# A change to a kernel

A Trainium2 kernel in raw Bass. Each change is traced through the code before it is run; then its result is given, and at the end why.

## The inputs

From the reference program:

~~~python
kernel_name = 'mk_prb_d1_jaxref_r8_2d1c0c'
~~~

The reference program's inputs, by name, type and shape:

~~~text
L0_attn_x: float32 [32, 256, 128]
L0_attn_wq: float32 [16, 128, 8]
L0_attn_bq: float32 [16, 1, 8]
L0_attn_wk: float32 [16, 128, 8]
L0_attn_bk: float32 [16, 1, 8]
L0_attn_wv: float32 [16, 128, 8]
L0_attn_bv: float32 [16, 1, 8]
L0_attn_wo: float32 [128, 128]
L0_attn_bo: float32 [128]
L0_ffn_W_r: float32 [128, 128]
L0_ffn_W_k: float32 [128, 128]
L0_ffn_W_v: float32 [128, 128]
L0_ffn_mu_r: float32 [128]
L0_ffn_mu_k: float32 [128]
~~~

## The kernel

This version passes the check below.

~~~python
from contextlib import ExitStack
import concourse.bass as bass
from concourse import mybir
F32 = mybir.dt.float32
BF16 = mybir.dt.bfloat16
ALU = mybir.AluOpType
ACT = mybir.ActivationFunctionType
AX_X = mybir.AxisListType.X
P = 128
B, S, D = 32, 256, 128
H = 16
E = D // H
ST = S // P
SCALE = float(E) ** -0.5
EPS = 1e-5
G = 4
NG = H // G
SW = 32
VW = SW // 2
MW = VW + E + 1
Q_PARTS = "hhhmlm"
K_PARTS = "mlhhhm"
TERMS = len(Q_PARTS)
KS = TERMS * E
RG = P // 2
KE = KS + 3
Q_SLOTS = {"h": (0, 3, 1), "m": (3, 6, 2), "l": (4, 5, 1)}
K_SLOTS = {"h": (2, 5, 1), "m": (0, 6, 5), "l": (1, 2, 1)}
SPILLS = 5
HALF = H // 2
PR = HALF // 2
W_Q, W_K, W_V, W_O, W_R, W_KK, W_VV = range(7)
C_BQ, C_BK, C_BV, C_MUR, C_MUK = range(5)
T_FIRST, T_LAST = -4, B
TURN = 4
LOOP = (1, 7)
LEAD = 2
WARM = 9
def rows_of(u):
    return u // HALF, (u % HALF) // 2, u % 2
def split_attention_ffn_kernel(nc, x, weights, columns, bo, out):
    assert all(Q_PARTS[i] == p for p, s in Q_SLOTS.items() for i in range(*s))
    assert all(K_PARTS[i] == p for p, s in K_SLOTS.items() for i in range(*s))
    spill = nc.dram_tensor("spill", [2, 2, TERMS, P, S], BF16, kind="Internal").ap()
    with ExitStack() as ctx:
        def sb(name, shape, dt=F32):
            return ctx.enter_context(nc.sbuf_tensor(name, shape, dt))
        def psum(name, shape, dt=F32):
            return ctx.enter_context(nc.psum_tensor(name, shape, dt))
        def sem(name):
            return ctx.enter_context(nc.semaphore(name))
        w = sb("w", [P, 7, D])
        col = sb("col", [P, 5])
        bo_all = sb("bo_all", [P, D])
        ident = sb("ident", [P, P])
        ident16 = sb("ident16", [P, P], BF16)
        x_in = [sb(f"x_in{i}", [P, ST, D]) for i in range(TURN)]
        stats = sb("stats", [P, ST, 6])
        moments = sb("moments", [P, ST, 2])
        var_eps = sb("var_eps", [P, ST])
        minus_half = sb("minus_half", [P, ST])
        rstd = sb("rstd", [P, ST])
        scratch = sb("scratch", [P, ST])
        xn = sb("xn", [P, ST, D])
        xn_t = [sb(f"xn_t{i}", [P, 1 + S]) for i in range(TURN)]
        qk_h = sb("qk_h", [P, 2, S], BF16)
        qk_rest = sb("qk_rest", [P, 2, S])
        qk_m = sb("qk_m", [P, 2, S], BF16)
        qk_l = sb("qk_l", [P, 2, S], BF16)
        ops = [sb(f"ops{i}", [P, 2, 2, PR, S], BF16) for i in range(2)]
        neg_max = [sb(f"neg_max{i}", [P, ST, 2, PR]) for i in range(2)]
        max_rest = [sb(f"max_rest{i}", [P, ST, 2, PR]) for i in range(2)]
        zeros = sb("zeros", [P, ST, 2, PR])
        max_parts = [sb(f"max_parts{i}", [P, ST, 2, 3, PR], BF16) for i in range(2)]
        shift = [sb(f"shift{i}", [2 * 3 * PR, S], BF16) for i in range(2)]
        probs = [sb(f"probs{i}", [P, G, ST, S]) for i in range(2)]
        val = [sb(f"val{i}", [P, ST, H // 2, 3, VW]) for i in range(2)]
        mixed = sb("mixed", [P, 2, S])
        inv_den = sb("inv_den", [P, ST * H])
        att = sb("att", [P, ST * H, E])
        att_t = sb("att_t", [P, S])
        dx = sb("dx", [P, S])
        mixed_x = [sb(f"mixed_x{i}", [P, 2, S]) for i in range(2)]
        gate = sb("gate", [P, ST * D])
        act_r = sb("act_r", [P, S])
        act_sq = sb("act_sq", [P, S])
        ffn = sb("ffn", [P, ST * D])
        x_bo = [sb(f"x_bo{i}", [P, ST, D]) for i in range(TURN)]
        rest = [sb(f"rest{i}", [P, ST * D]) for i in range(2)]
        y = [sb(f"y{i}", [P, ST * D]) for i in range(2)]
        bank_max = [psum(f"bank_max{i}", [P, ST, S]) for i in range(2)]
        bank_exp = [psum(f"bank_exp{i}", [P, ST, S]) for i in range(2)]
        bank_val = psum("bank_val", [P, 2, S])
        misc_a, misc_b, misc_c = (psum(f"misc_{i}", [P, 2 * S]) for i in "abc")
        shift_bank = misc_c[0:2 * 3 * PR, 0:S // 2].bitcast(BF16)
        weights_in = sem("weights_in")
        ident_zero, ident_made, consts_made = sem("ident_zero"), sem("ident_made"), sem("consts_made")
        k_filled = [sem(f"k_filled{i}") for i in range(2)]
        val_made = sem("val_made")
        x_in_done = [sem(f"x_in_done{i}") for i in range(TURN)]
        stats_done, moments_done, var_done, rstd_done = (sem("stats_done"), sem("moments_done"), sem("var_done"),
                                                         sem("rstd_done"))
        tables_in = sem("tables_in")
        xn_done, xn_t_psum, xn_t_done = sem("xn_done"), sem("xn_t_psum"), sem("xn_t_done")
        qk_psum = [sem(f"{a}_psum") for a in "qk"]
        h_done = [sem(f"{a}_h_done") for a in "qk"]
        qk_rest_done = [sem(f"{a}_rest_done") for a in "qk"]
        m_done, l_done = sem("m_done"), sem("l_done")
        spill_done = sem("spill_done")
        ops_in = [sem(f"ops_in{i}") for i in range(2)]
        max_scores = [sem(f"max_scores{u}") for u in range(H)]
        max_done = [sem(f"max_done{u}") for u in range(H)]
        max_h = [sem(f"max_h{i}") for i in range(2)]
        max_rest1 = [sem(f"max_rest1_{i}") for i in range(2)]
        max_m = [sem(f"max_m{i}") for i in range(2)]
        max_split = [sem(f"max_split{i}") for i in range(2)]
        shift_psum = [sem(f"shift_psum{i}") for i in range(2)]
        shift_done = [sem(f"shift_done{i}") for i in range(2)]
        shift_in = [sem(f"shift_in{i}") for i in range(2)]
        exp_scores = [sem(f"exp_scores{u}") for u in range(H)]
        exp_done = [sem(f"exp_done{u}") for u in range(H)]
        val_psum, val_done = sem("val_psum"), sem("val_done")
        mix_psum = [sem(f"mix_psum{g}") for g in range(NG)]
        mixed_done, tokens_psum = sem("mixed_done"), sem("tokens_psum")
        inv_done, att_done = sem("inv_done"), sem("att_done")
        att_t_psum, att_t_done, wo_psum = sem("att_t_psum"), sem("att_t_done"), sem("wo_psum")
        dx_done, mu_dx_done, mix_tokens_done = sem("dx_done"), sem("mu_dx_done"), sem("mix_tokens_done")
        hidden_psum, gate_psum, act_r_done, gate_done = (sem("hidden_psum"), sem("gate_psum"), sem("act_r_done"),
                                                         sem("gate_done"))
        act_sq_done, ffn_psum, ffn_done = sem("act_sq_done"), sem("ffn_psum"), sem("ffn_done")
        x_bo_done, rest_done, y_done = sem("x_bo_done"), sem("rest_done"), sem("y_done")
        out_done = [sem(f"out_done{i}") for i in range(2)]
        N_WEIGHT_DMAS = 3
        def after(eng, semaphore, count):
            if not isinstance(count, int) or count > 0:
                eng.wait_ge(semaphore, count)
        def steps(eng, step, transfers=()):
            def straight(t):
                def n(d):
                    return min(t + d + 1, B)
                step(t, t % TURN, n, lambda d, m: 16 * m * n(d), lambda d: 16 * min((t + d) // 2 + 1, B // 2),
                     lambda d: 16 * min((t + d) // TURN + 1, B // TURN), lambda d: 0 <= t + d < B)
            for t in range(T_FIRST, TURN * LOOP[0]):
                straight(t)
            with eng.Fori(*LOOP) as k:
                done = {j: eng.compute_val(k * TURN + (j + 1)) for j in range(-3, TURN + 5)}
                transferred = {(j, m): eng.compute_val(k * (16 * m * TURN) + 16 * m * (j + 1))
                               for m in transfers for j in range(-1, TURN + 2)}
                pair = {j: eng.compute_val(k * (8 * TURN) + 16 * (j + 1)) for j in range(-2, TURN // 2 + 2)}
                quad = {j: eng.compute_val(k * 16 + 16 * (j + 1)) for j in range(0, 3)}
                for c in range(TURN):
                    step(k * TURN + c, c, lambda d, c=c: done[c + d], lambda d, m, c=c: transferred[c + d, m],
                         lambda d, c=c: pair[(c + d) // 2], lambda d, c=c: quad[(c + d) // TURN], lambda d: True)
            for t in range(TURN * LOOP[1], T_LAST + 1):
                straight(t)
        x_dram = x.rearrange("b (n p) d -> b p n d", p=P)
        out_dram = out.rearrange("b (n p) d -> b p n d", p=P)
        block = ctx.enter_context(nc.Block())
        @block.sync
        def _(sp):
            def load_x(b, parity):
                return sp.dma_start(x_in[parity][:, :, :], x_dram[b]).then_inc(x_in_done[parity], 16)
            load_x(0, 0)
            sp.dma_start(w[:, :, :], weights).then_inc(weights_in, 16)
            sp.dma_start(col[:, :], columns).then_inc(weights_in, 16)
            sp.dma_start(bo_all[:, :], bo.partition_broadcast(P)).then_inc(weights_in, 16)
            for b in range(1, TURN):
                load_x(b, b)
            def load_ops(half, p, spilled, before):
                after(sp, spill_done, spilled)
                after(sp, ops_in[half], before)
                for r in range(2):
                    src = spill[p].rearrange("a s (e g pr) c -> g (s e) a (pr c)", e=E, pr=PR)[2 * half + r]
                    sp.dma_start(ops[p][RG * r:RG * r + KS, half], src).then_inc(ops_in[half], 16)
            def load_shift(half, p, count, before):
                after(sp, shift_done[half], count)
                after(sp, shift_in[half], before)
                for r in range(2):
                    sp.dma_start(ops[p][RG * r + KS:RG * r + KE, half, 0],
                                 shift[half][3 * PR * r:3 * PR * (r + 1), :]).then_inc(shift_in[half], 16)
            def spill_l(p, n):
                slots = (Q_SLOTS["l"][0], TERMS + K_SLOTS["l"][0])
                sp.wait_ge(l_done, n(2))
                dst = spill[p].rearrange("a s p c -> (a s) p c")[slots[0]:slots[1] + 1:slots[1] - slots[0]]
                sp.dma_start(dst.rearrange("a p c -> p a c"), qk_l[:, :, :]).then_inc(spill_done, 16)
            def spill_part(p, part, tile, made, n):
                for a, slots in enumerate((Q_SLOTS[part], K_SLOTS[part])):
                    sp.wait_ge(made[a], n(2))
                    dst = spill[p, a, slots[0]:slots[1]:slots[2]].rearrange("s p c -> p s c")
                    src = tile[:, a, :].unsqueeze(1).broadcast_to([P, len(range(*slots)), S])
                    sp.dma_start(dst, src).then_inc(spill_done, 16)
            def step(t, c, n, moved, paired, quad, live):
                p = c % 2
                if live(4) and live(0):
                    sp.wait_ge(x_bo_done, n(0))
                    sp.wait_ge(xn_done, n(0))
                    load_x(t + 4, c)
                if live(1):
                    after(sp, exp_scores[H - 1], n(-1))
                    load_ops(1, 1 - p, moved(1, SPILLS), moved(0, 2))
                if live(2):
                    after(sp, ops_in[0], moved(0, 2))
                    after(sp, ops_in[1], moved(0, 2))
                    after(sp, spill_done, moved(1, SPILLS))
                    spill_part(p, "h", qk_h, h_done, n)
                if live(0):
                    load_shift(1, p, n(0), moved(-1, 2))
                if live(2):
                    spill_part(p, "m", qk_m, (m_done, m_done), n)
                    spill_l(p, n)
                    after(sp, exp_scores[HALF - 1], n(0))
                    if not live(0):
                        sp.wait_ge(k_filled[p], 1)
                    load_ops(0, p, moved(2, SPILLS), moved(1, 2))
                if live(1):
                    load_shift(0, 1 - p, n(1), moved(0, 2))
                if live(-1):
                    sp.wait_ge(y_done, n(-1))
                    sp.dma_start(out_dram[t - 1], y[1 - p][:, :].rearrange("p (n d) -> p n d", n=ST)).then_inc(
                        out_done[1 - p], 16)
            steps(sp, step, (2, SPILLS))
            for i in range(2):
                sp.wait_ge(out_done[i], 16 * (B // 2))
        @block.gpsimd
        def _(pool):
            nc.gpsimd.memset(ident[:, :], 0.0).then_inc(ident_zero, 1)
            pool.wait_ge(ident_zero, 1)
            nc.gpsimd.affine_select(out=ident[:, :], in_=ident[:, :], compare_op=ALU.not_equal, fill=1.0, base=0,
                                    pattern=[[-1, P]], channel_multiplier=1).then_inc(ident_made, 1)
            nc.gpsimd.memset(ops[1][:, :, 1, :, :], 1.0).then_inc(k_filled[1], 1)
            pool.wait_ge(consts_made, 1)
            def split_max(half, count, before):
                m, zero = neg_max[half], zeros[:, :, :, :]
                part = [max_parts[half][:, :, :, j, :] for j in range(3)]
                last_unit = HALF * (half + 1) - 1
                after(pool, max_done[last_unit], count)
                after(pool, shift_psum[half], before)
                nc.gpsimd.tensor_tensor(part[0], m[:, :, :, :], zero, ALU.add).then_inc(max_h[half], 1)
                pool.wait_ge(max_h[half], count)
                nc.gpsimd.tensor_tensor(max_rest[half][:, :, :, :], m[:, :, :, :], part[0],
                                        ALU.subtract).then_inc(max_rest1[half], 1)
                pool.wait_ge(max_rest1[half], count)
                nc.gpsimd.tensor_tensor(part[1], max_rest[half][:, :, :, :], zero, ALU.add).then_inc(max_m[half], 1)
                pool.wait_ge(max_m[half], count)
                nc.gpsimd.tensor_tensor(part[2], max_rest[half][:, :, :, :], part[1],
                                        ALU.subtract).then_inc(max_split[half], 1)
            def step(t, c, n, moved, paired, quad, live):
                p = c % 2
                if live(3) and live(2):
                    pool.wait_ge(rstd_done, n(3))
                    after(pool, xn_t_psum, n(2))
                if live(2):
                    if not live(1):
                        pool.wait_ge(weights_in, 16 * N_WEIGHT_DMAS)
                    after(pool, rest_done, n(-2))
                    nc.gpsimd.tensor_tensor(x_bo[(c + 2) % TURN][:, :, :], x_in[(c + 2) % TURN][:, :, :],
                                            bo_all[:, :].unsqueeze(1).broadcast_to([P, ST, D]),
                                            ALU.add).then_inc(x_bo_done, 1)
                if live(3) and live(2):
                    for i in range(ST):
                        last = nc.gpsimd.tensor_scalar(xn[:, i, :], x_in[(c + 3) % TURN][:, i, :], moments[:, i, 0:1],
                                                       rstd[:, i:i + 1], ALU.subtract, ALU.mult)
                    last.then_inc(xn_done, 1)
                if live(2):
                    pool.wait_ge(qk_rest_done[0], n(2))
                    pool.wait_ge(qk_rest_done[1], n(2))
                    after(pool, spill_done, moved(1, SPILLS))
                if live(0):
                    pool.wait_ge(act_r_done, n(0))
                    after(pool, ffn_psum, n(-1))
                    nc.gpsimd.tensor_tensor(act_sq[:, :], act_r[:, :], act_r[:, :], ALU.mult).then_inc(act_sq_done, 1)
                if live(2) and live(1):
                    nc.gpsimd.tensor_copy(qk_m[:, :, :], qk_rest[:, :, :]).then_inc(m_done, 1)
                    pool.wait_ge(m_done, n(2))
                    nc.gpsimd.tensor_tensor(qk_l[:, :, :], qk_rest[:, :, :], qk_m[:, :, :],
                                            ALU.subtract).then_inc(l_done, 1)
                if live(-1):
                    pool.wait_ge(ffn_done, n(-1))
                    after(pool, y_done, n(-3))
                    pool.wait_ge(x_bo_done, n(-1))
                    nc.gpsimd.tensor_tensor(rest[1 - p][:, :], ffn[:, :],
                                            x_bo[(c - 1) % TURN][:, :, :].rearrange("p n d -> p (n d)"),
                                            ALU.add).then_inc(rest_done, 1)
                if live(1):
                    split_max(0, n(1), n(0))
                if live(2):
                    src = xn_t[(c + 2) % TURN]
                    prev, cur = src[:, 0:S], src[:, 1:1 + S]
                    mix = mixed_x[p]
                    pool.wait_ge(xn_t_done, n(2))
                    after(pool, mu_dx_done, n(1))
                    nc.gpsimd.tensor_tensor(dx[:, :], cur, prev, ALU.subtract).then_inc(dx_done, 1)
                    pool.wait_ge(dx_done, n(2))
                    after(pool, gate_psum, n(0))
                    nc.gpsimd.tensor_tensor(mix[:, :, :], dx[:, :].unsqueeze(1).broadcast_to([P, 2, S]),
                                            col[:, C_MUR:C_MUK + 1].unsqueeze(2).broadcast_to([P, 2, S]),
                                            ALU.mult).then_inc(mu_dx_done, 1)
                    pool.wait_ge(mu_dx_done, n(2))
                    nc.gpsimd.tensor_tensor(mix[:, :, :], mix[:, :, :], prev.unsqueeze(1).broadcast_to([P, 2, S]),
                                            ALU.add).then_inc(mix_tokens_done, 1)
                if live(4):
                    pool.wait_ge(var_done, n(4))
                    after(pool, xn_done, n(3))
                    nc.gpsimd.tensor_tensor(rstd[:, :], var_eps[:, :], minus_half[:, :], ALU.pow).then_inc(rstd_done, 1)
                if live(1):
                    split_max(1, n(1), n(0))
            steps(pool, step, (SPILLS,))
        @block.scalar
        def _(act):
            act.wait_ge(consts_made, 1)
            nc.scalar.activation(scratch[:, :], minus_half[:, :], ACT.Exp).then_inc(tables_in, 1)
            act.wait_ge(weights_in, 16 * N_WEIGHT_DMAS)
            def move_shift(half, count, before):
                act.wait_ge(shift_psum[half], count)
                after(act, shift_in[half], before)
                nc.scalar.copy(shift[half][:, :], shift_bank).then_inc(shift_done[half], 1)
            def move_qk(a, bank, n, moved):
                act.wait_ge(qk_psum[a], n(2))
                after(act, qk_rest_done[a], n(1))
                if a == 0:
                    after(act, spill_done, moved(1, SPILLS))
                nc.scalar.activation(qk_h[:, a, :], bank[:, 0:S], ACT.Identity,
                                     bias=col[:, C_BQ + a:C_BQ + a + 1]).then_inc(h_done[a], 1)
            def step(t, c, n, moved, paired, quad, live):
                p = c % 2
                if live(2):
                    move_qk(0, misc_c, n, moved)
                    move_qk(1, misc_b, n, moved)
                if live(0):
                    act.wait_ge(hidden_psum, n(0))
                    after(act, act_sq_done, n(-1))
                    nc.scalar.activation(act_r[:, :], misc_a[:, 0:S], ACT.Relu).then_inc(act_r_done, 1)
                for u in range(H):
                    if live(0):
                        g = u // G
                        act.wait_ge(exp_scores[u], n(0))
                        if u % G == 0:
                            after(act, mix_psum[(g - 2) % NG], n(0) if g >= 2 else n(-1))
                        nc.scalar.activation(probs[g % 2][:, u % G, :, :], bank_exp[u % 2][:, :, :], ACT.Exp,
                                             scale=SCALE).then_inc(exp_done[u], 1)
                    if u == 1 and live(0):
                        move_shift(1, n(0), moved(-1, 2))
                    if u == 1 and live(-1):
                        act.wait_ge(mix_psum[NG - 1], n(-1))
                        nc.scalar.copy(mixed[:, :, :], bank_val[:, :, :]).then_inc(mixed_done, 1)
                    if u == 3 and live(0):
                        act.wait_ge(gate_psum, n(0))
                        after(act, ffn_done, n(-1))
                        nc.scalar.activation(gate[:, :], misc_a[:, 0:S], ACT.Tanh, scale=0.5).then_inc(gate_done, 1)
                    if u == 7 and live(3):
                        act.wait_ge(xn_t_psum, n(3))
                        nc.scalar.copy(xn_t[(c + 3) % TURN][:, 1:1 + S], misc_c[:, 0:S]).then_inc(xn_t_done, 1)
                    if u == 7 and live(-1):
                        act.wait_ge(att_t_psum, n(-1))
                        after(act, wo_psum, n(-2))
                        nc.scalar.activation(att_t[:, :], misc_b[:, 0:S], ACT.Identity,
                                             bias=col[:, C_BV:C_BV + 1]).then_inc(att_t_done, 1)
                    if u == 9 and live(1):
                        move_shift(0, n(1), moved(0, 2))
                    if u == 11 and live(1):
                        act.wait_ge(val_psum, n(1))
                        if not live(0):
                            act.wait_ge(val_made, 1)
                        nc.scalar.copy(val[1 - p][:, :, :, 0:3:2, 0:E].rearrange("p n k s e -> p (n k) s e"),
                                       misc_b[:, 0:S].rearrange("p (k s e) -> p k s e", s=2, e=E)).then_inc(
                            val_done, 1)
            steps(act, step, (2, SPILLS))
        @block.vector
        def _(dve):
            for i in range(TURN):
                nc.vector.memset(xn_t[i][:, 0:1], 0.0)
            nc.vector.memset(zeros[:, :, :, :], 0.0)
            nc.vector.memset(minus_half[:, :], -0.5).then_inc(consts_made, 1)
            nc.vector.memset(bank_val[:, :, :], 0.0)
            nc.vector.memset(ops[0][:, :, 1, :, :], 1.0).then_inc(k_filled[0], 1)
            def fill_constants():
                nc.vector.tensor_scalar(w[:, W_VV, :], w[:, W_VV, :], 0.5, None, ALU.mult)
                nc.vector.tensor_copy(ident16[:, :], ident[:, :]).then_inc(consts_made, 1)
                for i in range(2):
                    blocks = val[i][:, :, :, :, :].rearrange("p n k b w -> p (n k) b w")
                    nc.vector.memset(blocks[:, :, :, 0:E], 0.0)
                    nc.vector.memset(blocks[:, :, :, E + 1:VW], 0.0)
                    nc.vector.memset(blocks[:, :, 1, E:E + 1], 0.0)
                    last = nc.vector.memset(blocks[:, :, 0:3:2, E:E + 1], 1.0)
                last.then_inc(val_made, 1)
            def take_high(a, bank, count, before):
                dve.wait_ge(h_done[a], count)
                after(dve, l_done, before)
                nc.vector.scalar_tensor_tensor(out=qk_rest[:, a, :], in0=bank[:, 0:S],
                                               scalar=col[:, C_BQ + a:C_BQ + a + 1], in1=qk_h[:, a, :],
                                               op0=ALU.add, op1=ALU.subtract).then_inc(qk_rest_done[a], 1)
            def normalise_first():
                dve.wait_ge(rstd_done, 1)
                for i in range(ST):
                    last = nc.vector.tensor_scalar(xn[:, i, :], x_in[0][:, i, :], moments[:, i, 0:1],
                                                   rstd[:, i:i + 1], ALU.subtract, ALU.mult)
                last.then_inc(xn_done, 1)
            def split_first():
                dve.wait_ge(qk_rest_done[0], 1)
                dve.wait_ge(qk_rest_done[1], 1)
                nc.vector.tensor_copy(qk_m[:, :, :], qk_rest[:, :, :]).then_inc(m_done, 1)
                dve.wait_ge(m_done, 1)
                nc.vector.tensor_tensor(qk_l[:, :, :], qk_rest[:, :, :], qk_m[:, :, :], ALU.subtract).then_inc(l_done, 1)
            by_head = misc_b[:, :].rearrange("p (k w) -> p k w", w=VW)
            def step(t, c, n, moved, paired, quad, live):
                p = c % 2
                for u in range(H):
                    v, ahead = (u + LEAD) % H, 1 + (u + LEAD) // H
                    if u == 11 and live(4):
                        dve.wait_ge(stats_done, n(4))
                        after(dve, xn_done, n(3))
                    if live(ahead):
                        hf, pr, r = rows_of(v ^ 1)
                        dve.wait_ge(max_scores[v], n(ahead))
                        if v % HALF == 0:
                            after(dve, max_split[hf], n(ahead - 1))
                        nc.vector.tensor_reduce(out=neg_max[hf][:, :, r, pr], in_=bank_max[v % 2][:, :, :], axis=AX_X,
                                                op=ALU.max, negate=True).then_inc(max_done[v], 1)
                    if u == 1 and live(2):
                        take_high(1, misc_b, n(2), n(1))
                        if not live(1):
                            split_first()
                    if u == 5 and live(-1):
                        dve.wait_ge(tokens_psum, n(-1))
                        nc.vector.reciprocal(inv_den[:, :], by_head[:, :, E]).then_inc(inv_done, 1)
                        dve.wait_ge(inv_done, n(-1))
                        after(dve, att_t_psum, n(-2))
                        nc.vector.tensor_tensor(att[:, :, :], by_head[:, :, 0:E],
                                                inv_den[:, :].unsqueeze(2).broadcast_to([P, ST * H, E]),
                                                ALU.mult).then_inc(att_done, 1)
                    if u == 7 and live(4):
                        dve.wait_ge(x_in_done[c], quad(4))
                        for i in range(ST):
                            last = nc.vector.bn_stats(stats[:, i, :], x_in[c][:, i, :])
                        last.then_inc(stats_done, 1)
                    if u == 9 and live(0):
                        dve.wait_ge(ffn_psum, n(0))
                        dve.wait_ge(gate_done, n(0))
                        after(dve, rest_done, n(-1))
                        nc.vector.scalar_tensor_tensor(out=ffn[:, :], in0=gate[:, :], scalar=1.0,
                                                       in1=misc_a[:, 0:S], op0=ALU.add,
                                                       op1=ALU.mult).then_inc(ffn_done, 1)
                    if u == 11 and live(4):
                        for i in range(ST):
                            last = nc.vector.bn_aggr(moments[:, i, :], stats[:, i, :])
                        last.then_inc(moments_done, 1)
                        dve.wait_ge(moments_done, n(4))
                        after(dve, rstd_done, n(3))
                        nc.vector.tensor_scalar(var_eps[:, :], moments[:, :, 1], EPS, None,
                                                ALU.add).then_inc(var_done, 1)
                        if not live(3):
                            normalise_first()
                    if u == 11 and live(3) and not live(2):
                        dve.wait_ge(weights_in, 16 * N_WEIGHT_DMAS)
                        dve.wait_ge(ident_made, 1)
                        fill_constants()
                    if u == 13 and live(-1):
                        dve.wait_ge(wo_psum, n(-1))
                        dve.wait_ge(rest_done, n(-1))
                        after(dve, out_done[1 - p], paired(-3))
                        nc.vector.tensor_tensor(y[1 - p][:, :], misc_a[:, 0:S], rest[1 - p][:, :],
                                                ALU.add).then_inc(y_done, 1)
                    if u == 15 and live(3):
                        take_high(0, misc_c, n(3), n(2))
            steps(dve, step, (SPILLS,))
        @block.tensor
        def _(pe):
            pe.wait_ge(ident_made, 1)
            for _ in range(WARM):
                nc.tensor.matmul(misc_a[:, 0:P], ident[:, :], ident[:, :], start=True, stop=True)
            def mix_values(g, count, before, parity):
                pe.wait_ge(exp_done[G * g + G - 1], count)
                if g == 0:
                    pe.wait_ge(val_done, count)
                    after(pe, mixed_done, before)
                fresh = g % 2 == 0
                for i in range(ST):
                    for j in range(G):
                        weights = val[parity][:, i, G * (g // 2) + j].rearrange("p b w -> p (b w)")
                        last = nc.tensor.matmul(bank_val[SW * j:SW * j + MW, g // 2, :],
                                                weights[:, 0:MW] if fresh else weights[:, VW:VW + MW],
                                                probs[g % 2][:, j, i, :], start=(fresh and i == 0),
                                                stop=(not fresh and i == ST - 1))
                last.then_inc(mix_psum[g], 1)
            def transpose_shift(half):
                for st in range(ST):
                    last = nc.tensor.transpose(shift_bank[:, st * P:(st + 1) * P],
                                               max_parts[half][:, st].rearrange("p r j k -> p (r j k)"),
                                               ident16[:, :])
                last.then_inc(shift_psum[half], 1)
            def project(c, n, live):
                moving = xn_t[(c + 3) % TURN][:, 1:1 + S]
                pe.wait_ge(xn_t_done, n(3))
                after(pe, shift_done[0], n(1))
                after(pe, qk_rest_done[0], n(2))
                if not live(2):
                    pe.wait_ge(weights_in, 16 * N_WEIGHT_DMAS)
                nc.tensor.matmul(misc_c[:, 0:S], w[:, W_Q, :], moving, start=True,
                                 stop=True).then_inc(qk_psum[0], 1)
                after(pe, val_done, n(1))
                after(pe, qk_rest_done[1], n(2))
                nc.tensor.matmul(misc_b[:, 0:S], w[:, W_K, :], moving, start=True,
                                 stop=True).then_inc(qk_psum[1], 1)
            def step(t, c, n, moved, paired, quad, live):
                p = c % 2
                for u in range(H):
                    hf, pr, r = rows_of(u)
                    v, ahead = (u + LEAD) % H, 1 + (u + LEAD) // H
                    max_hf, max_pr, _ = rows_of(v)
                    if live(0):
                        if u % HALF == 0:
                            pe.wait_ge(shift_in[hf], moved(0, 2))
                        after(pe, exp_done[(u - 2) % H], n(0) if u >= 2 else n(-1))
                    if u == HALF and live(2) and not live(1):
                        project(c, n, live)
                    if live(ahead):
                        if v % HALF == 0:
                            pe.wait_ge(ops_in[max_hf], moved(ahead, 2))
                        after(pe, max_done[(v - 2) % H], n(ahead) if v >= 2 else n(ahead - 1))
                    for i in range(ST):
                        if live(0):
                            rows = slice(RG * r, RG * r + KE)
                            exp_mm = nc.tensor.matmul(bank_exp[r][:, i, :], ops[p][rows, hf, 1, pr, i * P:(i + 1) * P],
                                                      ops[p][rows, hf, 0, pr, :], start=True, stop=True)
                        if live(ahead) and not live(0):
                            rows, of = slice(RG * r, RG * r + KS), ops[(p + ahead) % 2]
                            nc.tensor.matmul(bank_exp[r][:, i, :], of[rows, max_hf, 0, max_pr, i * P:(i + 1) * P],
                                             of[rows, max_hf, 1, max_pr, :], start=True, stop=True)
                        if live(ahead):
                            rows, of = slice(RG * (1 - r), RG * (1 - r) + KS), ops[(p + ahead) % 2]
                            max_mm = nc.tensor.matmul(bank_max[r][:, i, :],
                                                      of[rows, max_hf, 0, max_pr, i * P:(i + 1) * P],
                                                      of[rows, max_hf, 1, max_pr, :], start=True, stop=True)
                    if live(0):
                        exp_mm.then_inc(exp_scores[u], 1)
                    if live(ahead):
                        max_mm.then_inc(max_scores[v], 1)
                    if u == 1 and live(0):
                        pe.wait_ge(max_split[1], n(0))
                        pe.wait_ge(shift_done[0], n(0))
                        after(pe, qk_rest_done[0], n(2))
                        transpose_shift(1)
                    if u == 1 and live(-1):
                        mix_values(3, n(-1), n(-2), 1 - p)
                    if u == 3 and live(0):
                        pe.wait_ge(act_r_done, n(0))
                        for i in range(ST):
                            last = nc.tensor.matmul(misc_a[:, i * D:(i + 1) * D],
                                                    mixed_x[p][:, 0, i * P:(i + 1) * P], w[:, W_R, :],
                                                    start=True, stop=True)
                        last.then_inc(gate_psum, 1)
                    if u == 3 and live(-1):
                        pe.wait_ge(mixed_done, n(-1))
                        after(pe, qk_rest_done[1], n(2))
                        for st in range(ST):
                            for i in range(2):
                                k = ST * st + i
                                last = nc.tensor.transpose(misc_b[:, k * P:(k + 1) * P],
                                                           mixed[:, i, st * P:(st + 1) * P], ident[:, :])
                        last.then_inc(tokens_psum, 1)
                    if u == 5 and live(0):
                        mix_values(0, n(0), n(-1), p)
                    if u == 7 and live(0):
                        pe.wait_ge(act_sq_done, n(0))
                        pe.wait_ge(gate_done, n(0))
                        for i in range(ST):
                            last = nc.tensor.matmul(misc_a[:, i * D:(i + 1) * D], act_sq[:, i * P:(i + 1) * P],
                                                    w[:, W_VV, :], start=True, stop=True)
                        last.then_inc(ffn_psum, 1)
                    if u == 7 and live(3):
                        pe.wait_ge(xn_done, n(3))
                        after(pe, shift_done[1], n(0))
                        after(pe, qk_rest_done[0], n(2))
                        for i in range(ST):
                            last = nc.tensor.transpose(misc_c[:, i * P:(i + 1) * P], xn[:, i, :], ident[:, :])
                        last.then_inc(xn_t_psum, 1)
                    if u == 7 and live(-1):
                        pe.wait_ge(att_done, n(-1))
                        for st in range(ST):
                            last = nc.tensor.transpose(misc_b[:, st * P:(st + 1) * P],
                                                       att[:, st * H:(st + 1) * H].rearrange("p k e -> p (k e)"),
                                                       ident[:, :])
                        last.then_inc(att_t_psum, 1)
                    if u == 9 and live(0):
                        mix_values(1, n(0), n(-1), p)
                    if u == 9 and live(1):
                        pe.wait_ge(max_split[0], n(1))
                        after(pe, xn_t_done, n(3))
                        after(pe, shift_done[1], n(0))
                        if not live(0):
                            pe.wait_ge(consts_made, 2)
                        transpose_shift(0)
                    if u == 11 and live(1):
                        after(pe, att_t_done, n(-1))
                        after(pe, qk_rest_done[1], n(2))
                        for i in range(ST):
                            last = nc.tensor.matmul(misc_b[:, i * D:(i + 1) * D],
                                                    xn_t[(c + 1) % TURN][:, 1 + i * P:1 + (i + 1) * P], w[:, W_V, :],
                                                    start=True, stop=True)
                        last.then_inc(val_psum, 1)
                    if u == 11 and live(-1):
                        pe.wait_ge(att_t_done, n(-1))
                        after(pe, ffn_done, n(0))
                        for i in range(ST):
                            last = nc.tensor.matmul(misc_a[:, i * D:(i + 1) * D], att_t[:, i * P:(i + 1) * P],
                                                    w[:, W_O, :], start=True, stop=True)
                        last.then_inc(wo_psum, 1)
                    if u == 13 and live(0):
                        mix_values(2, n(0), n(-1), p)
                    if u == 15 and live(3) and (live(1) or not live(2)):
                        project(c, n, live)
                    if u == 15 and live(1):
                        pe.wait_ge(mix_tokens_done, n(1))
                        after(pe, y_done, n(-1))
                        after(pe, ffn_done, n(0))
                        nc.tensor.matmul(misc_a[:, 0:S], w[:, W_KK, :], mixed_x[1 - p][:, 1, :],
                                         start=True, stop=True).then_inc(hidden_psum, 1)
            steps(pe, step, (2,))
def kernel(L0_attn_x, L0_attn_wq, L0_attn_bq, L0_attn_wk, L0_attn_bk, L0_attn_wv, L0_attn_bv, L0_attn_wo, L0_attn_bo,
           L0_ffn_W_r, L0_ffn_W_k, L0_ffn_W_v, L0_ffn_mu_r, L0_ffn_mu_k):
    import numpy as np
    import concourse.bacc as bacc
    from concourse.bass_utils import run_bass_kernel_spmd
    def by_rows(a):
        return a.reshape(2, PR, 2, -1, E).transpose(3, 4, 0, 2, 1).reshape(-1, D)
    def by_strips(a):
        return a.reshape(2, 2, G, *a.shape[1:]).transpose(0, 2, 1, *range(3, a.ndim + 2)).reshape(a.shape)
    def by_heads(a):
        return by_strips(a).transpose(1, 0, 2).reshape(-1, D)
    wo = by_strips(np.asarray(L0_attn_wo).T.reshape(H, E, D)).reshape(D, D)
    weights = np.stack([by_rows(np.asarray(L0_attn_wq)), by_rows(np.asarray(L0_attn_wk)),
                        by_heads(np.asarray(L0_attn_wv)), wo, np.asarray(L0_ffn_W_r).T,
                        np.asarray(L0_ffn_W_k).T, np.asarray(L0_ffn_W_v).T], axis=1)
    columns = np.stack([by_rows(np.asarray(L0_attn_bq))[0], by_rows(np.asarray(L0_attn_bk))[0],
                        by_heads(np.asarray(L0_attn_bv))[0], np.asarray(L0_ffn_mu_r), np.asarray(L0_ffn_mu_k)], axis=1)
    arrays = {"x": np.asarray(L0_attn_x), "weights": weights, "columns": columns, "bo": np.asarray(L0_attn_bo)}
    arrays = {name: np.ascontiguousarray(a) for name, a in arrays.items()}
    nc = bacc.Bacc("TRN2", target_bir_lowering=False, num_devices=1)
    args = [nc.dram_tensor(name, a.shape, mybir.dt.from_np(a.dtype), kind="ExternalInput").ap()
            for name, a in arrays.items()]
    args.append(nc.dram_tensor("y_out", (B, S, D), F32, kind="ExternalOutput").ap())
    split_attention_ffn_kernel(nc, *args)
    r = run_bass_kernel_spmd(nc, [arrays], core_ids=[0])
    return r.results[0]["y_out"]
~~~

## The check

Each version is built for the chip and then run in the instruction-level simulator with its race detector on. The run must end, and the outputs must be finite and agree with the reference within bounds. A version can fail by a data race, a semaphore race, a deadlock, NaN or inf, wrong values, a read of memory that it has not written, or a refusal by the build. The simulator fills memory that was never written with NaN and refuses most reads of bytes that still belong to an earlier tile.

## Change 1, to the kernel above

~~~diff
--- before.py
+++ after.py
@@ -488,19 +488,25 @@
                                                max_parts[half][:, st].rearrange("p r j k -> p (r j k)"),
                                                ident16[:, :])
                 last.then_inc(shift_psum[half], 1)
-            def project(c, n, live):
-                moving = xn_t[(c + 3) % TURN][:, 1:1 + S]
-                pe.wait_ge(xn_t_done, n(3))
-                after(pe, shift_done[0], n(1))
-                after(pe, qk_rest_done[0], n(2))
-                if not live(2):
-                    pe.wait_ge(weights_in, 16 * N_WEIGHT_DMAS)
-                nc.tensor.matmul(misc_c[:, 0:S], w[:, W_Q, :], moving, start=True,
-                                 stop=True).then_inc(qk_psum[0], 1)
-                after(pe, val_done, n(1))
-                after(pe, qk_rest_done[1], n(2))
-                nc.tensor.matmul(misc_b[:, 0:S], w[:, W_K, :], moving, start=True,
-                                 stop=True).then_inc(qk_psum[1], 1)
+            def project_half(c, n, live, swap):
+                moving = xn_t[(c + 3) % TURN]
+                lower, upper = slice(0, RG), slice(RG, P)
+                if not swap:
+                    pe.wait_ge(xn_t_done, n(3))
+                    after(pe, shift_done[0], n(1))
+                    after(pe, qk_rest_done[0], n(2))
+                    after(pe, val_done, n(1))
+                    after(pe, qk_rest_done[1], n(2))
+                    if not live(2):
+                        pe.wait_ge(weights_in, 16 * N_WEIGHT_DMAS)
+                q_rows, k_rows = (upper, lower) if swap else (lower, upper)
+                q_mm = nc.tensor.matmul(misc_c[:, 0:S], w[q_rows, W_Q, :], moving[q_rows, 1:1 + S], start=not swap,
+                                        stop=swap)
+                k_mm = nc.tensor.matmul(misc_b[:, 0:S], w[k_rows, W_K, :], moving[k_rows, 1:1 + S], start=not swap,
+                                        stop=swap)
+                if swap:
+                    q_mm.then_inc(qk_psum[0], 1)
+                    k_mm.then_inc(qk_psum[1], 1)
             def step(t, c, n, moved, paired, quad, live):
                 p = c % 2
                 for u in range(H):
@@ -512,7 +518,9 @@
                             pe.wait_ge(shift_in[hf], moved(0, 2))
                         after(pe, exp_done[(u - 2) % H], n(0) if u >= 2 else n(-1))
                     if u == HALF and live(2) and not live(1):
-                        project(c, n, live)
+                        project_half(c, n, live, False)
+                    if u == HALF + 1 and live(2) and not live(1):
+                        project_half(c, n, live, True)
                     if live(ahead):
                         if v % HALF == 0:
                             pe.wait_ge(ops_in[max_hf], moved(ahead, 2))
@@ -607,8 +615,8 @@
                         last.then_inc(wo_psum, 1)
                     if u == 13 and live(0):
                         mix_values(2, n(0), n(-1), p)
-                    if u == 15 and live(3) and (live(1) or not live(2)):
-                        project(c, n, live)
+                    if u >= 14 and live(3) and (live(1) or not live(2)):
+                        project_half(c, n, live, u == 15)
                     if u == 15 and live(1):
                         pe.wait_ge(mix_tokens_done, n(1))
                         after(pe, y_done, n(-1))
~~~

### Trace

1. The diff, hunk by hunk.
- Hunk 1: `project` becomes `project_half(c, n, live, swap)`. It touches `misc_c`, `misc_b`, `w[:, W_Q/W_K]`, `xn_t`, and semaphores `xn_t_done`, `shift_done[0]`, `qk_rest_done`, `val_done`, `weights_in`, `qk_psum`. Each K=128 product becomes two K=64 products, on partitions 0:64 and 64:128.
- Hunk 2: at t = -2 the halves go at u == 8 and u == 9.
- Hunk 3: elsewhere the halves go at u == 14 and u == 15, under the old `live` condition.

2. Which steps call it? With T_FIRST = -4, `live(3)` first holds at t = -3. There `live(2)` is false, so u = 14 runs swap False and u = 15 runs swap True. At t = -2, `live(2) and not live(1)` selects u = 8 and 9, and `(live(1) or not live(2))` blocks u = 14/15. From t = -1 to t = 28 the pair is at 14/15, and t = 29 has no `live(3)`. The calls number 1 + 1 + 30 = 32 = B, each with both halves, so `qk_psum[0]` and `qk_psum[1]` each end at 32 as before.

3. Are the operands legal and in range? `w[q_rows, W_Q, :]` is [64, 128] and `moving[q_rows, 1:1 + S]` is [64, 256]. Starts are 0 or 64 on both, and the output is [128, 256] fp32 = 1 KiB inside one 2 KiB bank. Both operands of each call start on the same partition. No new allocation exists, so this closes.

4. Does moving the waits earlier make a cycle? At t = 0, u = 14 waits `xn_t_done` >= 4, `shift_done[0]` >= 2, `qk_rest_done[0]` >= 3, `val_done` >= 2, `qk_rest_done[1]` >= 3.
- `xn_t_done` comes from ScalarE's u == 7 block, `shift_done[0]` from its u == 9 block, and `val_done` from its u == 11 block. ScalarE needs only `exp_scores[0..11]`, the transposes of u = 7 and 9 and `val_psum` from u = 11, all issued earlier by TensorE.
- `qk_rest_done[0]` = 3 comes from VectorE's u == 15 of t = -1, and `qk_rest_done[1]` = 3 from its u == 1 of t = 0. Those need the projection of t = -1.
None needs anything TensorE issues after u = 14 of t = 0.

5. The same for t = -2, u = 8: `xn_t_done` >= 2 follows the transpose at u == 7. `shift_done[0]` and `val_done` have n(1) = 0 and are skipped. Both `qk_rest_done` need 1, from the projection at t = -3. At t = -3 the counts n(1), n(2) are 0 and `weights_in` is waited on. A middle loop trip, k = 3, c = 2 (t = 14), has the same offsets: `xn_t_done` >= 18, `val_done` >= 16. No cycle appears.

6. Do foreign readers still hold the banks at the first half? `misc_c` readers are the `xn_t` copy, the `shift_bank` copy and `take_high(0, ...)`; the three waits cover them. `misc_b` readers are the token and `att_t` reads, the `val` copy and `take_high(1, ...)`; the `val_done` wait and the last `qk_rest_done[1]` wait cover them, the earlier reads lying before `val_psum` through `att_t_done`. This closes.

7. Does another write enter the open accumulation groups? At u = 15, between the halves, only `bank_exp[1]` and `bank_max[1]` are written. At t = -2, u = 8/9, no score matmul is live. The `misc_c` transposes at u = 7, 9 and next u = 1 lie outside the pair. So `start=True` clears the bits once per bank and the second half adds to the first. The sum over 128 rows is complete: Q lower + Q upper, K upper + K lower. Wrong values from the flags are excluded.

8. Are the two writes to one bank ordered? Q lower writes `misc_c` from array rows 0-63 and Q upper writes `misc_c` from rows 64-127, over the same bytes and all four quadrants. `misc_b` has K upper, then K lower. These are different row tiles. The Trainium skill's PSUM page says different row tiles may not access one PSUM bank at the same time, that software must synchronise them, and that such writes into one bank × quadrant raise the collision error.

9. Is there a wait between them? The first half carries no increment: `if swap: q_mm.then_inc(...)` applies to the second only. In steady state TensorE waits at u = 15 on `exp_done[13]` and `max_done[15]` (v = 1, so (v - 2) % 16 = 15). Those are answers to matmuls issued before u = 14's projection halves, so neither proves Q lower or K upper finished. At t = -3 the two halves have no matmul and no wait between them: Q lower, K upper, Q upper, K lower run back to back. At t = -2, u = 9, the same holds.

10. Could queue order rescue the pair? The Trainium skill's TensorE page states matmuls start and end in program order, but small row tiles overlap, with starts about 4 ns apart. Timing on the tiles suggests Q upper, queued behind K upper on rows 64-127, starts after Q lower's stream nominally ended. That is a timing argument, not a wait: start order alone does not keep Q upper out of `misc_c` while Q lower drains.

11. How do the unchanged lines treat this? `bank_exp[r]` is always written from `RG * r`, also in the filler branch, and `bank_max[r]` always from `RG * (1 - r)`. The old projections and transposes used all 128 rows. So every bank previously had a single row tile or full-height writers. The change is the first place where two row tiles accumulate into one bank.

12. What of the consumers? ScalarE reads `misc_c` after `qk_psum[0]`, raised by Q upper. The page's program-order completion makes that increment cover Q lower in time. The write-write pair of step 8 is the stronger exposure.

13. Weighing: liveness, bank reuse, flags, operands and counts all close. The one open point is unsynchronised accumulation from rows 0-63 and rows 64-127 into `misc_c` and `misc_b`, met first at t = -3 where nothing separates the halves. Nominal tile timing may keep the streams apart, which leaves a real chance of passing. The likelier outcome is a reported PSUM conflict between two TensorE writes from different row tiles.

Verdict before the run: it fails with a data race (chance of passing: 36 in 100).

### Result

The version failed with a data race.

~~~text
PsumBankConflict: PSUM bank conflict (core 0): PE WRITE(misc_c) and the earlier PE WRITE(misc_c) both use PSUM bank 7, partitions 0-31, and nothing orders them: the earlier instruction is PE instruction #12 and engine PE is only synchronized with PE instructions through #11. PSUM collision: two Tensor Engine matmuls from different row tiles (stationary operands at SBUF partitions 0 and 64, tiling mode 64x128) write the same PSUM bank quadrant (partitions 0-127 and 0-127) without ordering. The PE array runs different row tiles of one tiling mode concurrently; on trn2 this is NRT error 1004 (PSUM_COLLISION) at 4 or more fp32 columns per matmul and silently wrong sums at 1-2 columns.
Prior Instruction I-2912 :  PE Matmult wait:S[weights_in]>=48 out=[dt.float32@misc_c_set:[[512, 128], [1, 256]]] in=[dt.float32@xn_t0_set+1:[[257, 64], [1, 256]], dt.float32@w_set:[[896, 64], [1, 128]]] start_tensor_calc=True stop_tensor_calc=False tile_size=(64, 128) tile_position=(0, 0) 
Current Instruction I-2914 :  PE Matmult out=[dt.float32@misc_c_set:[[512, 128], [1, 256]]] in=[dt.float32@xn_t0_set+16449:[[257, 64], [1, 256]], dt.float32@w_set+57344:[[896, 64], [1, 128]]] start_tensor_calc=False stop_tensor_calc=True tile_size=(64, 128) tile_position=(64, 0)  update:S[q_psum]++1
~~~

## Trying a fix

Steps 8 and 9 found this. I-2912 (PE #12, start partition 0) is Q lower at t = -3; I-2914 (64) is Q upper, both in `misc_c`, bank 7, synchronised only through #11. Each first half needs its own increment, awaited before its second; `misc_b` repeats the slip.

~~~diff
--- before.py
+++ after.py
@@ -104,4 +104,5 @@
         xn_done, xn_t_psum, xn_t_done = sem("xn_done"), sem("xn_t_psum"), sem("xn_t_done")
         qk_psum = [sem(f"{a}_psum") for a in "qk"]
+        qk_half = [sem(f"{a}_half") for a in "qk"]
         h_done = [sem(f"{a}_h_done") for a in "qk"]
         qk_rest_done = [sem(f"{a}_rest_done") for a in "qk"]
@@ -501,11 +502,15 @@
                         pe.wait_ge(weights_in, 16 * N_WEIGHT_DMAS)
                 q_rows, k_rows = (upper, lower) if swap else (lower, upper)
+                if swap:
+                    pe.wait_ge(qk_half[0], n(3))
                 q_mm = nc.tensor.matmul(misc_c[:, 0:S], w[q_rows, W_Q, :], moving[q_rows, 1:1 + S], start=not swap,
                                         stop=swap)
+                if swap:
+                    pe.wait_ge(qk_half[1], n(3))
                 k_mm = nc.tensor.matmul(misc_b[:, 0:S], w[k_rows, W_K, :], moving[k_rows, 1:1 + S], start=not swap,
                                         stop=swap)
-                if swap:
-                    q_mm.then_inc(qk_psum[0], 1)
-                    k_mm.then_inc(qk_psum[1], 1)
+                made = qk_psum if swap else qk_half
+                q_mm.then_inc(made[0], 1)
+                k_mm.then_inc(made[1], 1)
             def step(t, c, n, moved, paired, quad, live):
                 p = c % 2
~~~

Each second half now waits until its own bank's first half has completed, on `misc_c` and `misc_b` alike. The counts follow `n(3)`: 1 at t = -3, 2 at t = -2, up to 32. Each awaited matmul is issued earlier, so no cycle arises. Two more semaphores fit among the 256 on the core, of which some are reserved. What remains is a fault hidden behind the first stop, such as rounding or another bank hand-over; the trace's closed steps make that unlikely. Chance of passing: 90 in 100.

The patched version passed the check.

The run confirms that ordering each bank's two halves satisfies the check; the patched version was not run on a chip. The patch cures the fault: the increments sit on the first-half matmuls themselves. It gives up any overlap of the two halves within one bank, but leaves Q lower and K upper, in different banks, free to overlap. The waits for `misc_c` and `misc_b` were tested only together.

## Why change 1 failed

The Trainium skill's PSUM page leaves it to software to order writes from different row tiles into one bank quadrant. Before the change, one K=128 matmul per bank used all rows, so no second row tile existed.

A chip is exposed too: that page measured error 1004 at 4 or more fp32 columns, and these matmuls have 256. This kernel on a chip is not run.

The trace in hindsight. The forecast was right. Steps 8 and 9 decided it.

Step 5 is false where it says of t = -3 "the counts n(1), n(2) are 0": `min(t + d + 1, B)` gives n(1) = -1 and n(2) = 0. The four waits on them are still skipped.

Step 4 is too narrow where it says that ScalarE "needs only" the listed events. Before its u == 11 block of t = 0 it also waits on `hidden_psum`, `gate_psum`, `mix_psum[0]` and `shift_psum[1]`, among others. TensorE issues the work behind these before u = 14 of t = 0, so the finding of no cycle stands.

Step 6 leaves two readers out of its lists: `move_qk` on ScalarE reads `misc_c` and `misc_b`. `take_high` waits on `h_done` before it raises `qk_rest_done`, so the same waits cover them.

Step 10 gave an estimate of tile timing and rightly said that it is not a wait, yet step 13 took from it "a real chance of passing". The result settles that doubt as far as the check goes: it asks for an ordering, and a nominal gap supplies none. It does not show how the streams would overlap on a chip.

To carry over. When two matmuls from different row tiles of one tiling mode, such as halves at SBUF partitions 0 and 64, write the same quadrant of one PSUM bank, accumulating or not, look for a wait that shows the first has completed before the second is issued. A wait on an increment attached to the first matmul is one. TensorE queue order does not suffice across row tiles.
